# A change to a kernel

A Trainium2 kernel in raw Bass. Each change is traced through the code before it is run; then its result is given, and at the end why.

## The inputs

From the reference program:

~~~python
kernel_name = 'mk_gnn_ffn_d1_gnn_r8_6d8924'
_drawn_inputs = setup_inputs
def setup_inputs(seed: int=0):
    np.random.seed(seed)
    _w = jnp.asarray
    def _rec_inputs():
        import jax
        import jax.numpy as jnp
        _gk = jax.random.key(seed)
        x = -0.0003713 + 1 * jax.random.normal(jax.random.fold_in(_gk, 1), (6250, 256), jnp.float32)
        src = jax.random.randint(jax.random.fold_in(_gk, 2), (200000,), 0, 6250, jnp.int32)
        dst = jax.random.randint(jax.random.fold_in(_gk, 3), (200000,), 0, 6250, jnp.int32)
        _o = jnp.argsort(dst, stable=True)
        src = src[_o]
        dst = dst[_o]
        edge_type_8 = jax.random.randint(jax.random.fold_in(_gk, 12), (200000,), 0, 8, jnp.int32)
        return (x, src, dst, edge_type_8)
    x, src, dst, edge_type_8 = _rec_inputs()
    def _L0_gnn_setup():
        import jax, jax.numpy as jnp
        import numpy as np
        N, E, D, R, L = (6250, 31250, 256, 8, 3)
        key = jax.random.key(seed)
        k = jax.random.split(key, 7)
        scale = 1.0 / np.sqrt(D)
        x = jax.random.normal(k[0], (N, D), dtype=jnp.float32)
        edge_index = jax.random.randint(k[1], (2, E), 0, N, dtype=jnp.int64)
        edge_type = jax.random.randint(k[2], (E,), 0, R, dtype=jnp.int64)
        W_rel = jax.random.normal(k[3], (L, R, D, D), dtype=jnp.float32) * scale
        W_root = jax.random.normal(k[4], (L, D, D), dtype=jnp.float32) * scale
        bias = jax.random.normal(k[5], (L, D), dtype=jnp.float32) * 0.02
        return {'x': x, 'edge_index': edge_index, 'edge_type': edge_type, 'W_rel': W_rel, 'W_root': W_root, 'bias': bias}
    _L0_gnn_all = _L0_gnn_setup()
    _L0_gnn_in = {k: v for k, v in _L0_gnn_all.items() if k in ('W_rel', 'W_root', 'bias')}
    del _L0_gnn_all
    def _L0_ffn_setup():
        import jax, jax.numpy as jnp
        import numpy as np
        EPS = 1e-08
        key = jax.random.key(seed)
        kx, kw, kb = jax.random.split(key, 3)
        B, S, K, N = (64, 512, 256, 256)
        x = jax.random.normal(kx, (B, S, K), dtype=jnp.float32)
        bound_w = np.sqrt(6.0 / K) / np.sqrt(1.0 + 5.0)
        weight = jax.random.uniform(kw, (N, K), dtype=jnp.float32, minval=-bound_w, maxval=bound_w)
        bound_b = 1.0 / np.sqrt(K)
        bias = jax.random.uniform(kb, (N,), dtype=jnp.float32, minval=-bound_b, maxval=bound_b)
        return {'x': x, 'weight': weight, 'bias': bias}
    _L0_ffn_all = _L0_ffn_setup()
    _L0_ffn_in = {k: v for k, v in _L0_ffn_all.items() if k in ('weight', 'bias')}
    del _L0_ffn_all
    return {'x': x, 'src': src, 'dst': dst, 'edge_type_8': edge_type_8, 'L0_gnn_W_rel': _L0_gnn_in['W_rel'], 'L0_gnn_W_root': _L0_gnn_in['W_root'], 'L0_gnn_bias': _L0_gnn_in['bias'], 'L0_ffn_weight': _L0_ffn_in['weight'], 'L0_ffn_bias': _L0_ffn_in['bias']}
def setup_inputs(seed=0):
    import zlib
    import numpy as np
    out = dict(_drawn_inputs(seed))
    spreads = {}
    factors = {'L0_gnn_bias': 8.0, 'L0_ffn_bias': 200.0}
    for name, (base, spread) in spreads.items():
        noise = np.random.default_rng([zlib.crc32(name.encode()), seed]).standard_normal(out[name].shape)
        drawn = base * np.exp(spread * noise) if base else spread * noise
        out[name] = jnp.asarray(drawn.astype(out[name].dtype))
    for name, factor in factors.items():
        out[name] = (out[name] * factor).astype(out[name].dtype)
    return out
~~~

## The kernel

This version passes the check below. Parts that the changes do not touch are left out, as marked.

~~~python
from contextlib import ExitStack
import concourse.bass as bass
from concourse import mybir
N, D, E, R, L = 6250, 256, 200000, 8, 3
P = 128
KH = D // P
TILES = -(-N // P)
LAST_ROWS = N - (TILES - 1) * P
NP_ = TILES * P
CH = 3
TE = CH * P
TPG = 9
GROUPS = -(-E // (TE * TPG))
TRIPLES = GROUPS * TPG
CHUNKS = TRIPLES * CH
WIN = 16
SLOTS = P + WIN
BLOCKS = -(-TRIPLES // P)
FULL_BLOCKS = TRIPLES // P
LAST_TRIPLES = TRIPLES - FULL_BLOCKS * P
FULL_TRIPLES = E // TE
TAIL = E - FULL_TRIPLES * TE
AHEAD = 3
NO_TYPE = 1 << 17
META = 12
XC = 6
XCHUNKS = 8
LN_EPS = 1e-5
LOG_EPS = 1e-8
assert TRIPLES == FULL_TRIPLES + 2 and 0 < TAIL < TE and BLOCKS == FULL_BLOCKS + 1 and TILES == XC * XCHUNKS + 1
assert WIN * R == P and GROUPS > TILES
def gnn_ffn(nc, x, src, dst, etype, w_rel, w_root, gnn_bias, ffn_w, ffn_b, out):
    fp32, bf16 = mybir.dt.float32, mybir.dt.bfloat16
    i32, u32 = mybir.dt.int32, mybir.dt.uint32
    ALU = mybir.AluOpType
    ACT = mybir.ActivationFunctionType
    AX = mybir.AxisListType.X
    DVE = mybir.EngineType.DVE
    ds = bass.ds
    tables = [nc.dram_tensor(f"node_table{i}", [NP_, D], fp32, kind="Internal").ap() for i in range(2)]
    span_dram = nc.dram_tensor("triple_span", [2, BLOCKS * P], fp32, kind="Internal").ap()
    meta_dram = nc.dram_tensor("group_meta", [GROUPS, META], i32, kind="Internal").ap()
    place_dram = nc.dram_tensor("group_place", [GROUPS, 3], fp32, kind="Internal").ap()
    end_dram = nc.dram_tensor("tile_end", [TILES, 1], i32, kind="Internal").ap()
    ctx = ExitStack()
    with ctx:
        def sb(name, shape, dt):
            return ctx.enter_context(nc.sbuf_tensor(name, shape, dt))
        def at(name, shape, dt, base, offset=0):
            return nc.alloc_sbuf_tensor_at(name, shape, dt, offset=base + offset)
        def sem(name):
            return ctx.enter_context(nc.semaphore(name))
# ... lines 53 to 60 left out
        code_f = sb("code_f", [P, BLOCKS, TE], fp32)
        src_raw = at("src_raw", [P, BLOCKS, TE], i32, wrel_at)
        type_raw = at("type_raw", [P, BLOCKS, TE], i32, wrel_at, edge_bytes)
        assert 2 * edge_bytes <= KH * R * D * 4
        src_f = src_raw[:, :, :].bitcast(fp32)
        key_f = dst_raw[:, :, :].bitcast(fp32)
        wroot = sb("wroot", [P, KH, D], fp32)
        bias_bc = sb("bias_bc", [P, L, D], fp32)
        fbias_bc = sb("fbias_bc", [P, D], fp32)
        agg = sb("agg", [P, KH, R, SLOTS], fp32)
        onehot = sb("onehot", [P, AHEAD, CH, P], fp32)
        onehot_x = sb("onehot_x", [P, CH, P], fp32)
        idx = sb("idx", [P, TRIPLES, CH], u32)
# ... lines 74 to 83 left out
        iota_i = sb("iota_i", [P, TILES * R], i32)
        meta_row = sb("meta_row", [1, GROUPS * META], i32)
        end_row = sb("end_row", [1, TILES + 1], i32)
        x_tile = sb("x_tile", [P, D], fp32)
        xT = sb("xT", [P, KH, P], fp32)
        new_x = sb("new_x", [P, D], fp32)
        eps_col = sb("eps_col", [P, 1], fp32)
        zero_col = sb("zero_col", [P, 1], fp32)
        ident = sb("ident", [P, P], fp32)
        ident_bf = sb("ident_bf", [P, P], bf16)
        stats = sb("stats", [P, XC + 1, 6], fp32)
        moments = sb("moments", [P, TILES + 1, 2], fp32)
        shift = sb("shift", [P, TILES, 1], fp32)
# ... lines 97 to 126 left out
        banks = [ctx.enter_context(nc.psum_tensor(f"bank{i}", [P, 512], fp32)) for i in range(8)]
        seg = [banks[i][:, 0:D].rearrange("p (h n) -> p h n", h=KH) for i in range(3)]
        out_ps = banks[3][:, 0:D]
        place_ps = banks[4][:, 0:P]
        extra_ps = banks[5][:, 0:D].rearrange("p (h n) -> p h n", h=KH)
        extra_out = banks[5][:, D:2 * D]
        lns_ps, lns_sign_ps = banks[5][:, 0:D], banks[5][:, D:2 * D]
        xT_ps = banks[6][:, 0:D].rearrange("p (h n) -> p h n", h=KH)
        root_ps = banks[6][:, D:2 * D]
        mag_ps = banks[7][:, 0:D].rearrange("p (h n) -> p h n", h=KH)
        sgn_ps = banks[7][:, D:D + P].bitcast(bf16).rearrange("p (h n) -> p h n", h=KH)
        x_loaded = [sem(f"x_loaded{c}") for c in range(XCHUNKS)]
        src_padded = sem("src_padded")
        edges_padded = sem("edges_padded")
        x_padded = sem("x_padded")
        src_loaded = sem("src_loaded")
# ... lines 143 to 174 left out
        first_stored = sem("first_stored")
        stored = sem("stored")
        rel_loaded = sem("rel_loaded")
        root_loaded = sem("root_loaded")
# ... lines 179 to 189 left out
        x_tile_loaded = sem("x_tile_loaded")
        xT_ps_ready = sem("xT_ps_ready")
        xT_ready = sem("xT_ready")
        root_ready = sem("root_ready")
        root_used = sem("root_used")
        out_ready = sem("out_ready")
        acc_set = sem("acc_set")
        group_done = sem("group_done")
        code_x_ready = sem("code_x_ready")
        onehot_x_ready = sem("onehot_x_ready")
        seg_x_ready = sem("seg_x_ready")
        sums_x_ready = sem("sums_x_ready")
        out_x_ready = sem("out_x_ready")
        acc_x_added = sem("acc_x_added")
        fin_ready = sem("fin_ready")
        dve_mark, act_mark = sem("dve_mark"), sem("act_mark")
        sp_mark, pe_mark = sem("sp_mark"), sem("pe_mark")
# ... lines 207 to 221 left out
        FULL_EDGES = FULL_BLOCKS * P * TE
        REST = FULL_TRIPLES - FULL_BLOCKS * P
        block = ctx.enter_context(nc.Block())
        @block.sync
        def _(sp):
            def load_weights(l):
                for h in range(KH):
                    sp.dma_start(wrel[:, h, :].rearrange("p (r e) -> p r e", r=R),
                                 w_rel[ds(l, 1), :, h * P:(h + 1) * P, :].rearrange("o r p e -> (o p) r e")).then_inc(rel_loaded, 16)
                sp.dma_start(wroot[:, :, :], w_root[ds(l, 1), :, :].rearrange("o (h p) e -> (o p) h e", p=P)).then_inc(root_loaded, 16)
            for c, (lo, hi) in enumerate(x_chunks):
                end = min(hi, TILES - 1)
                sp.dma_start(x_in[:, lo:end, :], x_full[:, lo:end, :]).then_inc(x_loaded[c], 16)
            sp.wait_ge(x_padded, 1)
            sp.dma_start(x_in[0:LAST_ROWS, TILES - 1, :], x[(TILES - 1) * P:N, :]).then_inc(x_loaded[-1], 16)
            sp.wait_ge(edges_padded, 2)
# ... lines 238 to 243 left out
            sp.dma_start(w_raw[:, :, :], ffn_w.rearrange("(h p) k -> p h k", p=P)).then_inc(ffn_loaded, 16)
            sp.dma_start(bias_bc[:, :, :], gnn_bias.unsqueeze(0).to_broadcast([P, L, D])).then_inc(biases_loaded, 16)
            sp.dma_start(fbias_bc[:, :], ffn_b.unsqueeze(0).to_broadcast([P, D])).then_inc(biases_loaded, 16)
            for c, (lo, hi) in enumerate(x_chunks):
                sp.wait_ge(xn_ready, hi)
                sp.dma_start(tables[0][lo * P:hi * P, :].rearrange("(t p) d -> p t d", p=P), x_in[:, lo:hi, :]).then_inc(first_stored, 16)
            sp.wait_ge(span_taken, 1)
            sp.dma_start(span_dram.rearrange("m (b p) -> (m b) p", p=P), span_rows[:, :]).then_inc(span_stored, 16)
            sp.wait_ge(turned, 11)
            load_weights(0)
            sp.wait_ge(span_stored, 16)
            for m in range(2):
                sp.dma_start(span9[:, m, :], span_dram[m, 0:TRIPLES].rearrange("(g k) -> g k", k=TPG)).then_inc(span_loaded, 16)
            sp.wait_ge(meta_ready, 1)
            sp.dma_start(meta_dram, g_meta[:, :]).then_inc(meta_stored, 16)
            sp.dma_start(place_dram, g_place[:, :]).then_inc(meta_stored, 16)
            sp.wait_ge(meta_stored, 16 * 2)
            sp.dma_start(meta_row[:, :], meta_dram.rearrange("g m -> (g m)").unsqueeze(0)).then_inc(meta_loaded, 16)
            sp.dma_start(place_bc[:, :, :], place_dram.unsqueeze(0).to_broadcast([P, GROUPS, 3])).then_inc(place_loaded, 16)
            sp.wait_ge(ends_ready, 1)
            sp.dma_start(end_dram, tile_i[:, :]).then_inc(ends_stored, 16)
            sp.wait_ge(ends_stored, 16)
            sp.dma_start(end_row[0:1, 1:TILES + 1], end_dram.rearrange("t o -> (t o)").unsqueeze(0)).then_inc(ends_loaded, 16)
            for layer in range(L - 1):
                sp.wait_ge(out_ready, (layer + 1) * GROUPS)
                sp.wait_ge(stored, 16 * TILES * (layer + 1) + 16)
                load_weights(layer + 1)
            sp.wait_ge(out_stored, 16 * TILES)
        @block.gpsimd
        def _(pool):
            count = [0]
            def step(ins):
                count[0] += 1
                ins.then_inc(setup, 1)
                pool.wait_ge(setup, count[0])
            def iota_to(to, of, pattern, base, by_partition):
                step(pool.iota(of, pattern=pattern, base=base, channel_multiplier=by_partition))
                step(pool.tensor_copy(to, of))
            pool.memset(src_raw[:, FULL_BLOCKS, :], 0).then_inc(src_padded, 1)
            pool.memset(dst_raw[:, FULL_BLOCKS, :], 0).then_inc(edges_padded, 1)
            pool.memset(type_raw[:, FULL_BLOCKS, :], NO_TYPE).then_inc(edges_padded, 1)
            step(pool.memset(ident[:, :], 1.0))
            step(pool.affine_select(ident[:, :], ident[:, :], pattern=[[1, P]], compare_op=ALU.is_equal,
                                    fill=0.0, base=0, channel_multiplier=-1))
            pool.tensor_copy(ident_bf[:, :], ident[:, :]).then_inc(ident_ready, 1)
            pool.wait_ge(src_loaded, 16 * 5)
            pool.tensor_copy(src_f, src_raw[:, :, :]).then_inc(src_ready, 1)
            iota_to(tile_code[:, :], iota_i[:, :], [[P * R, TILES], [1, R]], 0, 0)
            iota_to(node_code[:, :], iota_i[:, 0:P], [[R, P]], 0, 0)
# ... lines 293 to 298 left out
            pool.sem_inc(iota_ready, 1)
            pool.wait_ge(idx_ready, 1)
            for layer in range(L):
                if layer == 0:
                    pool.wait_ge(first_stored, 16 * XCHUNKS)
                else:
                    pool.wait_ge(stored, 16 * TILES * layer + 16)
                for g in range(GROUPS):
                    for k in range(TPG if g < GROUPS - 1 else TPG - 1):
                        n = layer * TRIPLES + g * TPG + k
                        if k == 2:
                            tile = min(g, TILES - 1)
                            pool.wait_ge(xT_ps_ready, layer * GROUPS + g + 1)
                            pool.dma_start(x_tile[:, :], tables[layer % 2][tile * P:(tile + 1) * P, :]).then_inc(x_tile_loaded, 16)
                        if n >= TPG:
                            pool.wait_ge(onehot_ready, n - TPG + 1 + AHEAD)
                        for j in range(CH):
                            s = (k * CH + j) * D
                            pool.indirect_dma_start(
                                rows[:, s:s + D], None, tables[layer % 2],
# ... lines 319 to 321 left out
        def _(pe):
# ... lines 323 to 325 left out
            def products(to, hot, k):
                for h in range(KH):
                    for j in range(CH):
                        s = (k * CH + j) * D + h * P
                        last = nc.tensor.matmul(to[:, h, :], rows[:, s:s + P], hot[:, j, :], start=(j == 0), stop=(j == CH - 1))
                return last
            def extra_products(layer, k, more):
                with pe.If(more > 0):
                    pe.wait_ge(rel_loaded, 32 * (layer + 1))
                    with pe.Fori(0, more):
                        with pe.Fori(0, R) as r:
                            done = pe.snap(extras, min_val=0, max_val=1 << 20)
                            pe.wait_ge(onehot_x_ready, done + 1)
                            pe.sem_inc(pe_mark, 1)
                            products(extra_ps, onehot_x, k).then_inc(seg_x_ready, 1)
                            pe.wait_ge(sums_x_ready, done + 1)
                            pe.sem_inc(pe_mark, 1)
                            for h in range(KH):
                                last = nc.tensor.matmul(extra_out, sums_x[:, h, :], wrel[:, h, ds(r * D, D)],
                                                        start=(h == 0), stop=(h == KH - 1))
                            last.then_inc(out_x_ready, 1)
                            pe.reg_add(extras, extras, 1)
            def turn(gg):
                pe.wait_ge(x_tile_loaded, gg * 16 + 16)
                pe.wait_ge(root_used, gg + 1)
                pe.sem_inc(pe_mark, 1)
                for h in range(KH):
                    last = nc.tensor.transpose(xT_ps[:, h, :], x_tile[:, h * P:(h + 1) * P], ident[:, :])
                last.then_inc(xT_ps_ready, 1)
            def group(layer, g):
                gg = g + layer * GROUPS
                more = pe.value_load(meta_row[0:1, ds(g * META + (TPG + 2), 1)], min_val=0, max_val=TILES)
                for k in range(TPG):
                    n = g * TPG + (layer * TRIPLES + k)
                    pe.wait_ge(onehot_ready, n + 1)
                    if k < TPG - 1:
                        pe.wait_ge(gathered[k], gg * (16 * CH) + 16 * CH)
                    else:
                        with pe.If(g < GROUPS - 1):
                            pe.wait_ge(gathered[k], g * (16 * CH) + (layer * (GROUPS - 1) * (16 * CH) + 16 * CH))
                            pe.sem_inc(pe_mark, 1)
                    pe.wait_ge(agg_added, n + 1)
                    pe.sem_inc(pe_mark, 1)
                    products(seg[k % 3], onehot[:, k % AHEAD, :, :], k).then_inc(seg_ready, 1)
                    extra_products(layer, k, more)
                    if k == TPG // 2:
                        turn(gg)
                    if k == TPG - 2:
                        pe.wait_ge(root_loaded, 16 * (layer + 1))
                        pe.wait_ge(xT_ready, gg + 1)
                        pe.sem_inc(pe_mark, 1)
                        for h in range(KH):
                            last = nc.tensor.matmul(root_ps, xT[:, h, :], wroot[:, h, :], start=(h == 0), stop=(h == KH - 1))
                        last.then_inc(root_ready, 1)
                pe.wait_ge(rel_loaded, 32 * (layer + 1))
                pe.wait_ge(agg_ready, gg + 1)
                pe.wait_ge(group_done, gg + 1)
                pe.sem_inc(pe_mark, 1)
                for r in range(R):
                    for h in range(KH):
                        last = nc.tensor.matmul(out_ps, agg[:, h, r, 0:P], wrel[:, h, r * D:(r + 1) * D],
                                                start=(r == 0 and h == 0), stop=(r == R - 1 and h == KH - 1))
                last.then_inc(out_ready, 1)
            pe.wait_ge(ident_ready, 1)
            def turn_edges(of, first_bank):
                for j in range(CH):
                    for b in range(FULL_BLOCKS):
                        last = nc.tensor.transpose(banks[first_bank + j][:, b * P:(b + 1) * P], of[:, b, j * P:(j + 1) * P], ident[:, :])
                    last.then_inc(turned, 1)
            def turn_last(of, bank, first):
                for j in range(CH):
                    c = first + j * LAST_TRIPLES
                    last = nc.tensor.transpose(banks[bank][:, c:c + LAST_TRIPLES], of[0:LAST_TRIPLES, FULL_BLOCKS, j * P:(j + 1) * P],
                                               ident[0:LAST_TRIPLES, 0:LAST_TRIPLES])
                return last
# ... lines 401 to 404 left out
            pe.wait_ge(span_ready, 1)
            nc.tensor.transpose(banks[3][0:2 * BLOCKS, 0:P], span[:, :, :].rearrange("p m b -> p (m b)"), ident[:, :]).then_inc(span_turned, 1)
            pe.wait_ge(code_ready, 1)
            turn_edges(code_f[:, :, :], 4)
# ... lines 409 to 416 left out
            for m in range(KH):
                for kh in range(KH):
                    nc.tensor.transpose(banks[m][:, kh * P:(kh + 1) * P], w_raw[:, m, kh * P:(kh + 1) * P], ident[:, :])
                    nc.tensor.transpose(banks[2 + m][:, :].bitcast(bf16)[:, kh * P:(kh + 1) * P],
                                        w_sgn[:, m, kh * P:(kh + 1) * P], ident_bf[:, :])
                last = nc.tensor.matmul(banks[7][:, m * P:(m + 1) * P], ones[:, :], diag[:, m, :], start=True, stop=True)
            last.then_inc(w_transposed, 1)
            pe.wait_ge(w_taken, 1)
            pe.wait_ge(meta_loaded, 16)
            for layer in range(L - 1):
                with pe.Fori(0, GROUPS) as g:
                    group(layer, g)
            pe.wait_ge(ends_loaded, 16)
            with pe.Fori(0, TILES) as t:
                first = pe.value_load(end_row[0:1, ds(t, 1)], min_val=0, max_val=GROUPS)
                end = pe.value_load(end_row[0:1, ds(t + 1, 1)], min_val=0, max_val=GROUPS)
                with pe.If(end > first):
                    with pe.Fori(first, end) as g:
                        group(L - 1, g)
                pe.wait_ge(sgn_ready, t + 1)
                for h in range(KH):
                    nc.tensor.transpose(sgn_ps[:, h, :], sgn[:, h * P:(h + 1) * P], ident_bf[:, :])
                pe.wait_ge(mag_ready, t + 1)
                for h in range(KH):
                    last = nc.tensor.transpose(mag_ps[:, h, :], mag[:, h * P:(h + 1) * P], ident[:, :])
                last.then_inc(mag_transposed, 1)
                pe.wait_ge(magT_ready, t + 1)
                for h in range(KH):
                    nc.tensor.matmul(lns_ps, magT[:, h, :], wT[:, h, :], start=(h == 0), stop=(h == KH - 1))
                pe.wait_ge(sgnT_ready, t + 1)
                for h in range(KH):
                    last = nc.tensor.matmul(lns_sign_ps, sgnT[:, h, :], wsT[:, h, :], start=(h == 0), stop=(h == KH - 1))
                last.then_inc(lns_ready, 1)
        @block.scalar
        def _(act):
            def sums_of(t):
                return acc[:, ds(t, 1), :].rearrange("p o d -> p (o d)")
            act.sem_inc(stored, 16)
# ... lines 455 to 467 left out
            act.wait_ge(span_turned, 1)
            nc.scalar.copy(span_rows[:, :], banks[3][0:2 * BLOCKS, 0:P]).then_inc(span_taken, 1)
            for a, (to, bank) in enumerate(((code, 4), (key, 0))):
                for j in range(CH):
# ... lines 472 to 476 left out
            for a, to in enumerate((code, key)):
                cols = banks[7][:, a * CH * LAST_TRIPLES:(a + 1) * CH * LAST_TRIPLES]
                nc.scalar.copy(to[:, FULL_BLOCKS * P:TRIPLES, :], cols.rearrange("p (j t) -> p t j", j=CH)).then_inc(keys_taken, 1)
            act.wait_ge(biases_loaded, 32)
            act.wait_ge(first_stored, 16 * XCHUNKS)
            nc.scalar.copy(acc[:, :, :], bias_bc[:, 0:1, :].to_broadcast([P, TILES + 1, D])).then_inc(acc_set, 1)
            act.wait_ge(w_transposed, 1)
            for m in range(KH):
                nc.scalar.copy(wT[:, :, m * P:(m + 1) * P], banks[m][:, 0:D].rearrange("p (h n) -> p h n", h=KH))
                nc.scalar.copy(wsT[:, :, m * P:(m + 1) * P],
                               banks[2 + m][:, :].bitcast(bf16)[:, 0:D].rearrange("p (h n) -> p h n", h=KH))
            nc.scalar.copy(wmax_bc[:, :], banks[7][:, 0:D]).then_inc(w_taken, 1)
            act.wait_ge(ends_loaded, 16)
            def group(layer, g):
                gg = g + layer * GROUPS
                act.wait_ge(xT_ps_ready, gg + 2)
                act.sem_inc(act_mark, 1)
                nc.scalar.copy(xT[:, :, :], xT_ps).then_inc(xT_ready, 1)
                act.wait_ge(out_ready, gg + 1)
                act.sem_inc(act_mark, 1)
                nc.scalar.copy(agg[:, :, :, :].rearrange("p h r s -> p (h r s)"),
                               zero_col[:, :].to_broadcast([P, KH * R * SLOTS])).then_inc(agg_zeroed, 1)
            def groups_of(layer, t):
                first = act.value_load(end_row[0:1, ds(t, 1)], min_val=0, max_val=GROUPS)
                end = act.value_load(end_row[0:1, ds(t + 1, 1)], min_val=0, max_val=GROUPS)
                with act.If(end > first):
                    with act.Fori(first, end) as g:
                        group(layer, g)
                return end
            for layer in range(L - 1):
                with act.Fori(0, TILES) as t:
                    done = t + layer * TILES
                    end = groups_of(layer, t)
                    act.wait_ge(group_done, end + (layer * GROUPS + 1))
                    act.wait_ge(stored, done * 16 + 16)
                    act.sem_inc(act_mark, 1)
                    nc.scalar.activation(new_x[:, :], sums_of(t), ACT.Relu).then_inc(fin_ready, 1)
                    act.wait_ge(fin_ready, done + 1)
                    act.sem_inc(act_mark, 1)
                    nc.scalar.copy(sums_of(t), bias_bc[:, layer + 1, :]).then_inc(acc_set, 1)
                    act.dma_start(tables[(layer + 1) % 2][ds(t * P, P), :], new_x[:, :]).then_inc(stored, 16)
            act.dma_start(xres[:, :], x[0:P, :]).then_inc(x_res_loaded, 16)
            with act.Fori(0, TILES) as t:
                groups_of(L - 1, t)
                act.wait_ge(var_ready, t + (XCHUNKS + 1))
                nc.scalar.activation(moments[:, TILES, 1:2], moments[:, TILES, 1:2], ACT.Sqrt, bias=eps_col[:, :]).then_inc(std_ready, 1)
                act.wait_ge(z_ready, t + 1)
                nc.scalar.activation(sgn[:, :], z[:, :], ACT.Sign).then_inc(sgn_ready, 1)
                act.wait_ge(mag_transposed, t + 1)
                nc.scalar.copy(magT[:, :, :], mag_ps).then_inc(magT_ready, 1)
                nc.scalar.copy(sgnT[:, :, :], sgn_ps).then_inc(sgnT_ready, 1)
                act.wait_ge(lns_ready, t + 1)
                nc.scalar.activation(osgn[:, :], lns_sign_ps, ACT.Sign).then_inc(osgn_ready, 1)
                act.wait_ge(out_done, t + 1)
                act.sem_inc(act_mark, 1)
                with act.If(t < TILES - 1):
                    row = nc.s_assert_within(t * P, 0, (TILES - 2) * P, skip_runtime_bounds_check_because="the branch is taken for the full tiles alone")
                    act.dma_start(out[ds(row, P), :], res[:, :]).then_inc(out_stored, 16)
                with act.Else():
                    act.dma_start(out[(TILES - 1) * P:N, :], res[0:LAST_ROWS, :]).then_inc(out_stored, 16)
                act.wait_ge(out_stored, t * 16 + 16)
                act.sem_inc(act_mark, 1)
                with act.If(t < TILES - 2):
                    row = nc.s_assert_within(t * P + P, P, (TILES - 2) * P, skip_runtime_bounds_check_because="the branch is taken where a full tile follows")
                    act.dma_start(xres[:, :], x[ds(row, P), :]).then_inc(x_res_loaded, 16)
                with act.Else():
                    act.dma_start(xres[0:LAST_ROWS, :], x[(TILES - 1) * P:N, :]).then_inc(x_res_loaded, 16)
# ... lines 544 to 546 left out
        def _(dve):
            def sums_of(t):
                return acc[:, ds(t, 1), :].rearrange("p o d -> p (o d)")
            steps = [0]
            def chained(ins):
                steps[0] += 1
                ins.then_inc(prep_step, 1)
                dve.wait_ge(prep_step, steps[0])
            nc.vector.memset(x_in[:, TILES - 1, :], 0.0).then_inc(x_padded, 1)
            nc.vector.memset(eps_col[:, :], LN_EPS)
            nc.vector.memset(zero_col[:, :], 0.0)
            nc.vector.memset(end_row[0:1, 0:1], 0)
            dve.sem_inc(agg_added, 3)
            dve.sem_inc(root_used, 1)
            dve.sem_inc(group_done, 1)
            def statistics(c):
                lo, hi = x_chunks[c]
                dve.wait_ge(x_loaded[c], 32 if c == XCHUNKS - 1 else 16)
                for t in range(lo, hi):
                    last = nc.vector.bn_stats(stats[:, t - lo, :], x_in[:, t, :])
                last.then_inc(stats_ready, 1)
                dve.wait_ge(stats_ready, c + 1)
                for t in range(lo, hi):
                    last = nc.vector.bn_aggr(moments[:, t, :], stats[:, t - lo, :])
                last.then_inc(var_ready, 1)
            def scales(c):
                lo, hi = x_chunks[c]
                dve.wait_ge(std_ready, c + 1)
                nc.vector.reciprocal(moments[:, lo:hi, 1:2], moments[:, lo:hi, 1:2]).then_inc(inv_ready, 1)
                dve.wait_ge(inv_ready, c + 1)
                nc.vector.scalar_tensor_tensor(shift[:, lo:hi, :], moments[:, lo:hi, 0:1], -1.0, moments[:, lo:hi, 1:2],
                                               ALU.mult, ALU.mult).then_inc(shift_ready, 1)
# ... lines 579 to 639 left out
            def make_onehot(g, k):
                return nc.vector.tensor_tensor(
                    onehot[:, k % AHEAD, :, :], place_ps.unsqueeze(1).to_broadcast([P, CH, P]),
                    key[:, ds(g * TPG + k, 1), :].rearrange("p o c -> p (o c)").unsqueeze(2).to_broadcast([P, CH, P]),
                    ALU.is_equal)
# ... lines 645 to 658 left out
            def extra_tiles(layer, g, k, first, more):
                gg = g + layer * GROUPS
                with dve.If(more > 0):
                    dve.wait_ge(group_done, gg + 1)
                    dve.sem_inc(dve_mark, 1)
                    with dve.Fori(0, more) as i:
                        tile = nc.s_assert_within(first + i, 0, TILES - 1, skip_runtime_bounds_check_because="the group's greatest destination lies in the last of these tiles")
                        with dve.Fori(0, R) as r:
                            done = dve.snap(extras, min_val=0, max_val=1 << 20)
                            nc.vector.tensor_scalar(code_x[:, :], code[:, ds(g * TPG + k, 1), :].rearrange("p o c -> p (o c)"),
                                                    tile_code[:, ds(tile * R + r, 1)], None, ALU.subtract).then_inc(code_x_ready, 1)
                            dve.wait_ge(code_x_ready, done + 1)
                            dve.sem_inc(dve_mark, 1)
                            nc.vector.tensor_tensor(onehot_x[:, :, :], node_code[:, :].unsqueeze(1).to_broadcast([P, CH, P]),
                                                    code_x[:, :].unsqueeze(2).to_broadcast([P, CH, P]), ALU.is_equal).then_inc(onehot_x_ready, 1)
                            dve.wait_ge(seg_x_ready, done + 1)
                            dve.sem_inc(dve_mark, 1)
                            nc.vector.tensor_copy(sums_x[:, :, :], extra_ps).then_inc(sums_x_ready, 1)
                            dve.wait_ge(out_x_ready, done + 1)
                            dve.sem_inc(dve_mark, 1)
                            nc.vector.tensor_tensor(sums_of(tile), extra_out, sums_of(tile), ALU.add).then_inc(acc_x_added, 1)
                            dve.wait_ge(acc_x_added, done + 1)
                            dve.sem_inc(dve_mark, 1)
                            dve.reg_add(extras, extras, 1)
            def group(layer, g):
                gg = g + layer * GROUPS
                _, places = nc.values_load_multi_w_load_instructions(
                    meta_row[0:1, ds(g * META, TPG)], engines=[DVE], min_val=0, max_val=P - 1,
                    skip_runtime_bounds_check_because="each was masked to a place in a tile")
                root = dve.value_load(meta_row[0:1, ds(g * META + TPG, 1)], min_val=0, max_val=TILES)
                first = dve.value_load(meta_row[0:1, ds(g * META + (TPG + 1), 1)], min_val=0, max_val=TILES - 1)
                more = dve.value_load(meta_row[0:1, ds(g * META + (TPG + 2), 1)], min_val=0, max_val=TILES)
                dve.wait_ge(agg_zeroed, gg + 1)
                dve.sem_inc(dve_mark, 1)
                for k in range(TPG):
                    n = g * TPG + (layer * TRIPLES + k)
                    dve.wait_ge(seg_ready, n + 1)
                    dve.wait_ge(agg_added, n + 3)
                    dve.sem_inc(dve_mark, 1)
                    window = agg[:, :, :, ds(places[k], WIN)]
                    nc.vector.tensor_tensor(window, seg[k % 3].rearrange("p h (r w) -> p h r w", r=R), window, ALU.add).then_inc(agg_added, 1)
                    extra_tiles(layer, g, k, first, more)
                    make_onehot(g, k + AHEAD).then_inc(onehot_ready, 1)
                dve.wait_ge(agg_added, g * TPG + (layer * TRIPLES + TPG + 3))
                dve.sem_inc(dve_mark, 1)
                nc.vector.tensor_tensor(agg[:, :, :, 0:WIN], agg[:, :, :, 0:WIN], agg[:, :, :, P:SLOTS], ALU.add).then_inc(agg_ready, 1)
                dve.wait_ge(root_ready, gg + 1)
                dve.wait_ge(group_done, gg + 1)
                dve.sem_inc(dve_mark, 1)
                nc.vector.tensor_tensor(sums_of(root), root_ps, sums_of(root), ALU.add).then_inc(root_used, 1)
                dve.wait_ge(out_ready, gg + 1)
                dve.wait_ge(root_used, gg + 2)
                dve.sem_inc(dve_mark, 1)
                nc.vector.scalar_tensor_tensor(sums_of(first), out_ps, in_first[:, ds(g, 1)], sums_of(first), ALU.mult, ALU.add)
                nc.vector.scalar_tensor_tensor(sums_of(first + 1), out_ps, in_second[:, ds(g, 1)], sums_of(first + 1),
                                               ALU.mult, ALU.add).then_inc(group_done, 1)
            def groups_of(layer, t):
                start = dve.value_load(end_row[0:1, ds(t, 1)], min_val=0, max_val=GROUPS)
                end = dve.value_load(end_row[0:1, ds(t + 1, 1)], min_val=0, max_val=GROUPS)
                with dve.If(end > start):
                    with dve.Fori(start, end) as g:
                        group(layer, g)
                return end
            for layer in range(L - 1):
                dve.wait_ge(acc_set, layer * TILES + 1)
                with dve.Fori(0, TILES) as t:
                    groups_of(layer, t)
            dve.wait_ge(acc_set, (L - 1) * TILES + 1)
            def link(t, k, ins):
                ins.then_inc(dve_step, 1)
                dve.wait_ge(dve_step, t * 7 + (k + 1))
            with dve.Fori(0, TILES) as t:
# ... lines 731 to 733 left out
                dve.sem_inc(dve_mark, 1)
                nc.vector.scalar_tensor_tensor(x1[:, :], sums_of(t), 0.0, xres[:, :], ALU.max, ALU.add).then_inc(x1_ready, 1)
                dve.wait_ge(x1_ready, t + 1)
                nc.vector.bn_stats(stats[:, 0, :], x1[:, :]).then_inc(stats_ready, 1)
# ... lines 738 to 756 left out
_INS = ["x", "src", "dst", "edge_type_8", "L0_gnn_W_rel", "L0_gnn_W_root", "L0_gnn_bias", "L0_ffn_weight", "L0_ffn_bias"]
_OUTS = [((N, D), "float32")]
def kernel(**inputs):
# ... lines 760 to 765 left out
    for name in _INS:
        a = _np.ascontiguousarray(inputs[name])
        arrays[f"in_{name}_dram"] = a
        args.append(nc.dram_tensor(f"in_{name}_dram", a.shape, _mybir.dt.from_np(a.dtype), kind="ExternalInput").ap())
    for i, (shape, dtype) in enumerate(_OUTS):
        dt = _mybir.dt.from_np(_np.dtype(dtype))
        args.append(nc.dram_tensor(f"out_{i}_dram", shape, dt, kind="ExternalOutput").ap())
# ... lines 773 to 777 left out
~~~

## The check

Each version is built for the chip and then run in the instruction-level simulator with its race detector on. The run must end, and the outputs must be finite and agree with the reference within bounds. A version can fail by a data race, a semaphore race, a deadlock, NaN or inf, wrong values, a read of memory that it has not written, or a refusal by the build. The simulator fills memory that was never written with NaN and refuses most reads of bytes that still belong to an earlier tile.

## Change 1, to the kernel above

~~~diff
--- before.py
+++ after.py
@@ -64,7 +64,7 @@
         assert 2 * edge_bytes <= KH * R * D * 4
         src_f = src_raw[:, :, :].bitcast(fp32)
         key_f = dst_raw[:, :, :].bitcast(fp32)
-        wroot = sb("wroot", [P, KH, D], fp32)
+        wroot = sb("wroot", [P, L, KH, D], fp32)
         bias_bc = sb("bias_bc", [P, L, D], fp32)
         fbias_bc = sb("fbias_bc", [P, D], fp32)
         agg = sb("agg", [P, KH, R, SLOTS], fp32)
@@ -87,6 +87,8 @@
         x_tile = sb("x_tile", [P, D], fp32)
         xT = sb("xT", [P, KH, P], fp32)
         new_x = sb("new_x", [P, D], fp32)
+        nextT = sb("nextT", [P, KH, P], fp32)
+        one_row = sb("one_row", [1, P], fp32)
         eps_col = sb("eps_col", [P, 1], fp32)
         zero_col = sb("zero_col", [P, 1], fp32)
         ident = sb("ident", [P, P], fp32)
@@ -133,6 +135,8 @@
         lns_ps, lns_sign_ps = banks[5][:, 0:D], banks[5][:, D:2 * D]
         xT_ps = banks[6][:, 0:D].rearrange("p (h n) -> p h n", h=KH)
         root_ps = banks[6][:, D:2 * D]
+        nextT_ps = banks[7][:, 0:D].rearrange("p (h n) -> p h n", h=KH)
+        next_ps = banks[7][:, D:2 * D]
         mag_ps = banks[7][:, 0:D].rearrange("p (h n) -> p h n", h=KH)
         sgn_ps = banks[7][:, D:D + P].bitcast(bf16).rearrange("p (h n) -> p h n", h=KH)
         x_loaded = [sem(f"x_loaded{c}") for c in range(XCHUNKS)]
@@ -194,6 +198,9 @@
         root_used = sem("root_used")
         out_ready = sem("out_ready")
         acc_set = sem("acc_set")
+        nextT_ps_ready = sem("nextT_ps_ready")
+        nextT_ready = sem("nextT_ready")
+        next_ready = sem("next_ready")
         group_done = sem("group_done")
         code_x_ready = sem("code_x_ready")
         onehot_x_ready = sem("onehot_x_ready")
@@ -228,7 +235,6 @@
                 for h in range(KH):
                     sp.dma_start(wrel[:, h, :].rearrange("p (r e) -> p r e", r=R),
                                  w_rel[ds(l, 1), :, h * P:(h + 1) * P, :].rearrange("o r p e -> (o p) r e")).then_inc(rel_loaded, 16)
-                sp.dma_start(wroot[:, :, :], w_root[ds(l, 1), :, :].rearrange("o (h p) e -> (o p) h e", p=P)).then_inc(root_loaded, 16)
             for c, (lo, hi) in enumerate(x_chunks):
                 end = min(hi, TILES - 1)
                 sp.dma_start(x_in[:, lo:end, :], x_full[:, lo:end, :]).then_inc(x_loaded[c], 16)
@@ -251,6 +257,8 @@
             sp.dma_start(span_dram.rearrange("m (b p) -> (m b) p", p=P), span_rows[:, :]).then_inc(span_stored, 16)
             sp.wait_ge(turned, 11)
             load_weights(0)
+            for l in range(L):
+                sp.dma_start(wroot[:, l, :, :], w_root[ds(l, 1), :, :].rearrange("o (h p) e -> (o p) h e", p=P)).then_inc(root_loaded, 16)
             sp.wait_ge(span_stored, 16)
             for m in range(2):
                 sp.dma_start(span9[:, m, :], span_dram[m, 0:TRIPLES].rearrange("(g k) -> g k", k=TPG)).then_inc(span_loaded, 16)
@@ -264,6 +272,15 @@
             sp.dma_start(end_dram, tile_i[:, :]).then_inc(ends_stored, 16)
             sp.wait_ge(ends_stored, 16)
             sp.dma_start(end_row[0:1, 1:TILES + 1], end_dram.rearrange("t o -> (t o)").unsqueeze(0)).then_inc(ends_loaded, 16)
+            sp.wait_ge(first_stored, 16 * XCHUNKS)
+            def load_tile(g, tile):
+                sp.wait_ge(xT_ps_ready, g + 1)
+                sp.sem_inc(sp_mark, 1)
+                sp.dma_start(x_tile[:, :], tables[0][ds(tile * P, P), :]).then_inc(x_tile_loaded, 16)
+            with sp.Fori(0, TILES) as g:
+                load_tile(g, g)
+            with sp.Fori(TILES, GROUPS) as g:
+                load_tile(g, TILES - 1)
             for layer in range(L - 1):
                 sp.wait_ge(out_ready, (layer + 1) * GROUPS)
                 sp.wait_ge(stored, 16 * TILES * (layer + 1) + 16)
@@ -306,10 +323,6 @@
                 for g in range(GROUPS):
                     for k in range(TPG if g < GROUPS - 1 else TPG - 1):
                         n = layer * TRIPLES + g * TPG + k
-                        if k == 2:
-                            tile = min(g, TILES - 1)
-                            pool.wait_ge(xT_ps_ready, layer * GROUPS + g + 1)
-                            pool.dma_start(x_tile[:, :], tables[layer % 2][tile * P:(tile + 1) * P, :]).then_inc(x_tile_loaded, 16)
                         if n >= TPG:
                             pool.wait_ge(onehot_ready, n - TPG + 1 + AHEAD)
                         for j in range(CH):
@@ -368,14 +381,14 @@
                     pe.sem_inc(pe_mark, 1)
                     products(seg[k % 3], onehot[:, k % AHEAD, :, :], k).then_inc(seg_ready, 1)
                     extra_products(layer, k, more)
-                    if k == TPG // 2:
+                    if layer == 0 and k == TPG // 2:
                         turn(gg)
-                    if k == TPG - 2:
-                        pe.wait_ge(root_loaded, 16 * (layer + 1))
+                    if layer == 0 and k == TPG - 2:
+                        pe.wait_ge(root_loaded, 16 * L)
                         pe.wait_ge(xT_ready, gg + 1)
                         pe.sem_inc(pe_mark, 1)
                         for h in range(KH):
-                            last = nc.tensor.matmul(root_ps, xT[:, h, :], wroot[:, h, :], start=(h == 0), stop=(h == KH - 1))
+                            last = nc.tensor.matmul(root_ps, xT[:, h, :], wroot[:, 0, h, :], start=(h == 0), stop=(h == KH - 1))
                         last.then_inc(root_ready, 1)
                 pe.wait_ge(rel_loaded, 32 * (layer + 1))
                 pe.wait_ge(agg_ready, gg + 1)
@@ -423,16 +436,35 @@
             last.then_inc(w_transposed, 1)
             pe.wait_ge(w_taken, 1)
             pe.wait_ge(meta_loaded, 16)
-            for layer in range(L - 1):
-                with pe.Fori(0, GROUPS) as g:
-                    group(layer, g)
             pe.wait_ge(ends_loaded, 16)
-            with pe.Fori(0, TILES) as t:
+            def groups_of(layer, t):
                 first = pe.value_load(end_row[0:1, ds(t, 1)], min_val=0, max_val=GROUPS)
                 end = pe.value_load(end_row[0:1, ds(t + 1, 1)], min_val=0, max_val=GROUPS)
                 with pe.If(end > first):
                     with pe.Fori(first, end) as g:
-                        group(L - 1, g)
+                        group(layer, g)
+            def next_root(layer, done):
+                pe.wait_ge(fin_ready, done + 1)
+                pe.wait_ge(acc_set, done + 1)
+                pe.sem_inc(pe_mark, 1)
+                for h in range(KH):
+                    last = nc.tensor.transpose(nextT_ps[:, h, :], new_x[:, h * P:(h + 1) * P], ident[:, :])
+                last.then_inc(nextT_ps_ready, 1)
+                nc.tensor.matmul(next_ps, one_row[:, :], bias_bc[0:1, layer + 1, :], start=True, stop=False)
+                pe.wait_ge(nextT_ready, done + 1)
+                pe.sem_inc(pe_mark, 1)
+                for h in range(KH):
+                    last = nc.tensor.matmul(next_ps, nextT[:, h, :], wroot[:, layer + 1, h, :], start=False, stop=(h == KH - 1))
+                last.then_inc(next_ready, 1)
+            for layer in range(L - 1):
+                with pe.Fori(0, TILES) as t:
+                    groups_of(layer, t)
+                    with pe.If(t > 0):
+                        next_root(layer, t + (layer * TILES - 1))
+                    pe.sem_inc(pe_mark, 1)
+                next_root(layer, layer * TILES + TILES - 1)
+            with pe.Fori(0, TILES) as t:
+                groups_of(L - 1, t)
                 pe.wait_ge(sgn_ready, t + 1)
                 for h in range(KH):
                     nc.tensor.transpose(sgn_ps[:, h, :], sgn[:, h * P:(h + 1) * P], ident_bf[:, :])
@@ -489,9 +521,10 @@
             act.wait_ge(ends_loaded, 16)
             def group(layer, g):
                 gg = g + layer * GROUPS
-                act.wait_ge(xT_ps_ready, gg + 2)
-                act.sem_inc(act_mark, 1)
-                nc.scalar.copy(xT[:, :, :], xT_ps).then_inc(xT_ready, 1)
+                if layer == 0:
+                    act.wait_ge(xT_ps_ready, gg + 2)
+                    act.sem_inc(act_mark, 1)
+                    nc.scalar.copy(xT[:, :, :], xT_ps).then_inc(xT_ready, 1)
                 act.wait_ge(out_ready, gg + 1)
                 act.sem_inc(act_mark, 1)
                 nc.scalar.copy(agg[:, :, :, :].rearrange("p h r s -> p (h r s)"),
@@ -503,18 +536,33 @@
                     with act.Fori(first, end) as g:
                         group(layer, g)
                 return end
+            def turned_tile(done):
+                act.wait_ge(nextT_ps_ready, done + 1)
+                act.sem_inc(act_mark, 1)
+                nc.scalar.copy(nextT[:, :, :], nextT_ps).then_inc(nextT_ready, 1)
+            def next_sums(t, done):
+                act.wait_ge(next_ready, done + 1)
+                act.sem_inc(act_mark, 1)
+                nc.scalar.copy(sums_of(t), next_ps).then_inc(acc_set, 1)
             for layer in range(L - 1):
                 with act.Fori(0, TILES) as t:
                     done = t + layer * TILES
                     end = groups_of(layer, t)
+                    with act.If(t > 0):
+                        turned_tile(t + (layer * TILES - 1))
                     act.wait_ge(group_done, end + (layer * GROUPS + 1))
                     act.wait_ge(stored, done * 16 + 16)
                     act.sem_inc(act_mark, 1)
                     nc.scalar.activation(new_x[:, :], sums_of(t), ACT.Relu).then_inc(fin_ready, 1)
                     act.wait_ge(fin_ready, done + 1)
                     act.sem_inc(act_mark, 1)
-                    nc.scalar.copy(sums_of(t), bias_bc[:, layer + 1, :]).then_inc(acc_set, 1)
                     act.dma_start(tables[(layer + 1) % 2][ds(t * P, P), :], new_x[:, :]).then_inc(stored, 16)
+                    with act.If(t > 0):
+                        before = nc.s_assert_within(t - 1, 0, TILES - 2, skip_runtime_bounds_check_because="the branch is taken for tiles that have one in front")
+                        next_sums(before, t + (layer * TILES - 1))
+                    act.sem_inc(act_mark, 1)
+                turned_tile(layer * TILES + TILES - 1)
+                next_sums(TILES - 1, layer * TILES + TILES - 1)
             act.dma_start(xres[:, :], x[0:P, :]).then_inc(x_res_loaded, 16)
             with act.Fori(0, TILES) as t:
                 groups_of(L - 1, t)
@@ -555,6 +603,7 @@
             nc.vector.memset(x_in[:, TILES - 1, :], 0.0).then_inc(x_padded, 1)
             nc.vector.memset(eps_col[:, :], LN_EPS)
             nc.vector.memset(zero_col[:, :], 0.0)
+            nc.vector.memset(one_row[:, :], 1.0)
             nc.vector.memset(end_row[0:1, 0:1], 0)
             dve.sem_inc(agg_added, 3)
             dve.sem_inc(root_used, 1)
@@ -685,7 +734,8 @@
                 _, places = nc.values_load_multi_w_load_instructions(
                     meta_row[0:1, ds(g * META, TPG)], engines=[DVE], min_val=0, max_val=P - 1,
                     skip_runtime_bounds_check_because="each was masked to a place in a tile")
-                root = dve.value_load(meta_row[0:1, ds(g * META + TPG, 1)], min_val=0, max_val=TILES)
+                if layer == 0:
+                    root = dve.value_load(meta_row[0:1, ds(g * META + TPG, 1)], min_val=0, max_val=TILES)
                 first = dve.value_load(meta_row[0:1, ds(g * META + (TPG + 1), 1)], min_val=0, max_val=TILES - 1)
                 more = dve.value_load(meta_row[0:1, ds(g * META + (TPG + 2), 1)], min_val=0, max_val=TILES)
                 dve.wait_ge(agg_zeroed, gg + 1)
@@ -702,12 +752,13 @@
                 dve.wait_ge(agg_added, g * TPG + (layer * TRIPLES + TPG + 3))
                 dve.sem_inc(dve_mark, 1)
                 nc.vector.tensor_tensor(agg[:, :, :, 0:WIN], agg[:, :, :, 0:WIN], agg[:, :, :, P:SLOTS], ALU.add).then_inc(agg_ready, 1)
-                dve.wait_ge(root_ready, gg + 1)
                 dve.wait_ge(group_done, gg + 1)
-                dve.sem_inc(dve_mark, 1)
-                nc.vector.tensor_tensor(sums_of(root), root_ps, sums_of(root), ALU.add).then_inc(root_used, 1)
+                if layer == 0:
+                    dve.wait_ge(root_ready, gg + 1)
+                    dve.sem_inc(dve_mark, 1)
+                    nc.vector.tensor_tensor(sums_of(root), root_ps, sums_of(root), ALU.add).then_inc(root_used, 1)
+                    dve.wait_ge(root_used, gg + 2)
                 dve.wait_ge(out_ready, gg + 1)
-                dve.wait_ge(root_used, gg + 2)
                 dve.sem_inc(dve_mark, 1)
                 nc.vector.scalar_tensor_tensor(sums_of(first), out_ps, in_first[:, ds(g, 1)], sums_of(first), ALU.mult, ALU.add)
                 nc.vector.scalar_tensor_tensor(sums_of(first + 1), out_ps, in_second[:, ds(g, 1)], sums_of(first + 1),
~~~

### Trace

1. The hunks in order.
- `wroot` becomes [P, L, KH, D]: 2 KiB to 6 KiB per partition.
- New `nextT` (1 KiB), `one_row` (512 B).
- New PSUM views: `nextT_ps` = bank 7 columns 0:256, `next_ps` = bank 7 columns 256:512.
- New semaphores `nextT_ps_ready`, `nextT_ready`, `next_ready`.
- SP: wroot leaves `load_weights`; three DMAs load all layers; two loops of `load_tile` fill `x_tile`.
- Pool: its `x_tile` DMA goes.
- PE: `turn` and the root product only in layer 0; `groups_of` per tile; `next_root`.
- ACT: xT copy only in layer 0; `turned_tile` and `next_sums` replace the bias copy into `acc`.
- DVE: `one_row` memset; root load and root add only in layer 0.

2. Space. The visible growth is 5.5 KiB per partition. `rows`, `acc` and others are allocated in left-out lines, so no total can be formed.

3. Weights. `root_loaded` receives 3 × 16 = 48, and PE waits `root_loaded, 16 * L` = 48, the full count of all three DMAs. `next_root` runs after at least one layer-0 group has passed that wait, provided groups exist by tile 1. They do: tile 0's root add must precede its finish, and the last tile's too. `wroot[:, layer + 1, ...]` indexes 1 and 2, both loaded. Closed.

4. The x tile path. GROUPS: 200000 / 3456 gives 58; TILES is 49. SP loops g = 0..48 with tile g, then 49..57 with tile 48, matching the removed `min(g, TILES - 1)`. Each waits `xT_ps_ready, g + 1`, as Pool did in layer 0. PE waits `gg * 16 + 16`; 58 loads meet 58 waits. SP first waits for `first_stored` 128, so table 0 is in DRAM. Could SP's loop hold up something PE needs? wrel 0, meta and ends are issued before it; weights for layer 1 need all 58 `out_ready` anyway. No cycle. Layer 0's stores go to table 1, so `tables[0]` is not overwritten under SP's reads.

5. Does `acc_set` still mean the right thing? ACT adds 1 at the start, then one per `next_sums`. Layer 0 yields 49, so DVE's `acc_set, layer * TILES + 1` = 50 for layer 1 is met only when every row holds bias plus root. Layer 1 brings it to 99 = 2 * 49 + 1. Closed.

6. Deadlock across the tile loops, layer 0.
- t = 0: PE runs its groups and skips `next_root`. ACT runs groups, waits `group_done`, writes `new_x`, `fin_ready` = 1, stores.
- t = 1: PE `next_root(0)` waits `fin_ready` 1 and `acc_set` 1, both met. ACT after its groups waits `nextT_ps_ready` 1, copies, `nextT_ready` = 1; later waits `next_ready` 1.
- t = 25: PE needs `fin_ready` 25, from ACT's t = 24, and `acc_set` 25, from `next_sums` of tile 23 also in ACT's t = 24. That one needs `next_ready` 24, from PE's t = 24. Each refers backwards.
- Tail: PE `next_root(48)` needs `fin_ready` 49 and `acc_set` 49; ACT's t = 48 gives both before `turned_tile(48)`. No cycle.

7. `new_x` reuse. At t = 1 ACT's Relu overwrites `new_x`; `turned_tile(0)` before it waited on the transposes that read the old value, and `stored, done * 16 + 16` = 32 covers the store. At a layer's start, t = 0 has no `turned_tile`, but the previous tail had one. Ordered.

8. `acc` rows. `next_sums(t - 1)` writes row t-1 after `group_done` covered that tile's end; the old bias copy wrote the row even earlier. Relu's read precedes on ACT, with `fin_ready` waited. The value is bias + new_x·W_root, which is the old sum in another order. `nextT` is rewritten only after `nextT_ps_ready` of the next tile, itself after `acc_set`, hence after the product that read it. Closed.

9. `one_row` [1, 128] and `bias_bc[0:1, layer + 1, :]` [1, 256] give K = 1, 128 output partitions, 256 fp32 columns: legal. The memset is early in DVE's stream, and PE waits on later DVE instructions before using it. The bias has been waited for by ACT (`biases_loaded, 32`) before `acc_set`. Closed.

10. Accumulation in bank 7. The bias product has start=True and clears the bank's written bits, including those of `nextT_ps`. No later accumulation uses `nextT_ps`, so the two following products add properly onto `next_ps`. Values hold.

11. Bank 7 between PE and ACT. PE issues `last.then_inc(nextT_ps_ready, 1)` and right after it `nc.tensor.matmul(next_ps, one_row[:, :], ...)`. The wait `pe.wait_ge(nextT_ready, done + 1)` comes after that matmul. ACT waits `nextT_ps_ready, done + 1` and then reads `nextT_ps`. Is there any order between that read and the bias matmul's write? ACT's condition is met by the transpose, which precedes the matmul; PE's wait on ACT comes later. No edge exists either way. The columns are disjoint (0:256 against 256:512), but both lie in bank 7 and on all four quadrants. The Trainium skill's PSUM page says that two engines in one bank × quadrant collide even at disjoint columns, with wrong read data, and that guarding must go by bank.

12. Can timing keep the two apart? With a non-empty tile, ACT may still be zeroing `agg` (2304 elements, near 2 µs) when PE issues, which could hide the overlap. In the tail it cannot: PE needs `acc_set` 49, which ACT increments in its last `next_sums` just before `turned_tile(48)`. ACT then stands at the wait for the transposes, and both the copy and the 256-column product are released by the same completion. They overlap there, in both layers.

13. Neighbouring pairs. `xT_ps`/`root_ps` in bank 6 are separated: the root product waits `xT_ready`. `extra_ps`/`extra_out` in bank 5 wait `sums_x_ready`. Next tile's transposes into bank 7 wait `acc_set`, so after ACT's read of `next_ps`. Final-phase `sgn_ps` follows `sgn_ready`, later on ACT. Only the bias product lacks such an edge.

14. DVE. The removed `root_used` wait in layers 1 and 2 guarded the root add, which is gone; `group_done, gg + 1` still orders the sums. `root` is not used there. Closed.

15. Weighing. Synchronisation counts, values and liveness hold; space remains unseen. The one fault found is the unordered PE write and ACT read of bank 7 from step 11, present at every finished tile and overlapping in the tail. The forecast is a data race in the form of a PSUM bank conflict.

Verdict before the run: it fails with a data race (chance of passing: 10 in 100).

### Result

The version failed with a data race.

~~~text
PsumBankConflict: PSUM bank conflict (core 0): Activation READ(bank7) and the earlier PE WRITE(bank7) both use PSUM bank 7, partitions 0-31, and nothing orders them: the earlier instruction is PE instruction #281 and engine Activation is only synchronized with PE instructions through #280.
Prior Instruction I-16550 :  PE Matmult out=[dt.float32@bank7_set+256:[[512, 128], [1, 256]]] in=[dt.float32@bias_bc_set+256:[[768, 1], [1, 256]], dt.float32@one_row_set:[[128, 1], [1, 128]]] start_tensor_calc=True stop_tensor_calc=False tile_size=(32, 128) tile_position=(0, 0) 
Current Instruction I-18063 : ACT TensorCopy out=[dt.float32@nextT_set:[[256, 128], [1, 256]]] in=[dt.float32@bank7_set:[[512, 128], [1, 256]]]  update:S[nextT_ready]++1
~~~

## Trying a fix

Step 11 found it: the message's PE `Matmult` into `bank7_set+256` is the bias product, and the `Activation READ(bank7)` is the `nextT` copy. ACT is synchronized through #280, while that product is #281. The repair must place it behind `nextT_ready`.

~~~diff
--- before.py
+++ after.py
@@ -451,7 +451,7 @@
                     last = nc.tensor.transpose(nextT_ps[:, h, :], new_x[:, h * P:(h + 1) * P], ident[:, :])
                 last.then_inc(nextT_ps_ready, 1)
-                nc.tensor.matmul(next_ps, one_row[:, :], bias_bc[0:1, layer + 1, :], start=True, stop=False)
                 pe.wait_ge(nextT_ready, done + 1)
                 pe.sem_inc(pe_mark, 1)
+                nc.tensor.matmul(next_ps, one_row[:, :], bias_bc[0:1, layer + 1, :], start=True, stop=False)
                 for h in range(KH):
                     last = nc.tensor.matmul(next_ps, nextT[:, h, :], wroot[:, layer + 1, h, :], start=False, stop=(h == KH - 1))
~~~

The bias product now starts only after ACT's copy of `nextT_ps` has completed, so bank 7 passes from PE to ACT and back. Counts and the order within the accumulation stay the same, and ACT's copy needs only the transposes, so no cycle arises. The remaining risk is a second fault that the stop at this message hid, perhaps one that rests on left-out lines; the printed waits give no sign of it. Chance of passing: 87 in 100.

The patched version passed the check.

The pass confirms that the bias product was the unordered access and that no second fault lay behind it in the check; the patched version was not run on a chip. The patch cures the fault. It gives up the overlap of the bias product with ACT's copy, which was the fault itself. Moving the `nextT_ps_ready` increment onto the bias product would also order the two, so the repair did not have to place the product behind `nextT_ready`; no run tested that.

## Why change 1 failed

The deciding rule is on the PSUM page of the Trainium skill: two engines may not use one bank and quadrant at the same time, disjoint columns included. Before the change, the new sums of a row came from an SBUF copy of `bias_bc` on ACT, so no PE product in these loops wrote bank 7.

A run on a chip can go wrong too: the skill gives `PSUM_COLLISION`, status 1004 and wrong data for the reader, here `nextT`. How often the accesses would overlap on a chip was not measured.

The trace in hindsight. The forecast was right, and by the reported cause. Step 11 decided it, judging by bank and not by column. Step 12's claim that the tail makes the accesses overlap is timing reasoning that the checker did not need and no run shows. Its statement that one completion releases both is false: only ACT waits for the transposes' increment, while the bias product follows the transposes in PE order without a wait. The doubt on space in step 2, which rested on left-out allocations, was settled once the failing version had been built and reached the simulator. The pass of the patched version bears out, for the simulator, liveness in steps 4 to 6, the K = 1 product in step 9 and the accumulation in step 10.

To carry over. When an instruction is placed between the increment that releases another engine's PSUM access and the wait for that access, check whether it uses the same bank and quadrant, even at other columns.
